# A change to a kernel

A Trainium2 kernel in raw Bass. Each change is traced through the code before it is run; then its result is given, and at the end why.

## The inputs

From the reference program:

~~~python
kernel_name = 'mk_perceiver_d2_seqx_r8_ce5e40'
~~~

The reference program's inputs, by name, type and shape:

~~~text
x: float32 [8, 64, 256]
ctx_2048: float32 [8, 128, 256]
L0_xattn_Wq: float32 [256, 256]
L0_xattn_bq: float32 [256]
L0_xattn_Wkv: float32 [256, 512]
L0_xattn_bkv: float32 [512]
L0_xattn_Wp: float32 [256, 256]
L0_xattn_bp: float32 [256]
L0_attn_Wq: float32 [256, 2048]
L0_attn_Wk: float32 [256, 2048]
L0_attn_Wv: float32 [256, 2048]
L0_attn_Wo: float32 [2048, 256]
L0_attn_lambda_init: float32 [16]
L0_ffn_w_gate: float32 [256, 8]
L0_ffn_w_gate_up: float32 [8, 256, 256]
L0_ffn_w_down: float32 [8, 128, 256]
L0_ffn_w_sh_gate_up: float32 [256, 1024]
L0_ffn_w_sh_down: float32 [512, 256]
L1_xattn_q_w: float32 [256, 2048]
L1_xattn_q_b: float32 [2048]
L1_xattn_k_w: float32 [256, 2048]
L1_xattn_k_b: float32 [2048]
L1_xattn_v_w: float32 [256, 2048]
L1_xattn_v_b: float32 [2048]
L1_xattn_ki_w: float32 [256, 2048]
L1_xattn_ki_b: float32 [2048]
L1_xattn_vi_w: float32 [256, 2048]
L1_xattn_vi_b: float32 [2048]
L1_xattn_o_w: float32 [2048, 256]
L1_xattn_o_b: float32 [256]
L1_xattn_nq_s: float32 [2048]
L1_xattn_nkt_s: float32 [2048]
L1_xattn_nki_s: float32 [2048]
L1_attn_W_latent: float32 [256, 128]
L1_attn_b_latent: float32 [128]
L1_attn_W_d: float32 [256, 2048]
L1_attn_b_d: float32 [2048]
L1_attn_W_proj: float32 [2048, 256]
L1_attn_b_proj: float32 [256]
L1_ffn_Wg: float32 [8, 256]
L1_ffn_w1: float32 [8, 704, 256]
L1_ffn_w3: float32 [8, 704, 256]
L1_ffn_w2: float32 [8, 256, 704]
~~~

## The kernel

This version passes the check below. Parts that the changes do not touch are left out, as marked.

~~~python
from contextlib import ExitStack
import numpy as np
import concourse.bass as bass
from concourse import mybir
ALU = mybir.AluOpType
ACT = mybir.ActivationFunctionType
AX = mybir.AxisListType
F32 = mybir.dt.float32
F32R = mybir.dt.float32r
BF16 = mybir.dt.bfloat16
I16 = mybir.dt.int16
P = 128
D = 256
C2 = D // P
B, T = 8, 64
NT = B * T // P
NTOK = B * T
S = 128
NKT = B
H = 16
HD0 = 16
# ... lines 22 to 27 left out
LN255 = float(np.log(255.0))
RING = 4
SENT = -3.0e38
WA, WB = 768, 512
L0A = (0, 16, 768, 256)
# ... lines 33 to 37 left out
QB, KB, VB, NQ, NK, DB = 0, 16, 32, 48, 64, 80
# ... lines 39 to 50 left out
def build(nc, x_in, ctx_in, w_x0, w_l0a, w_l0f, w_l1p, w_l1x, w_l1a, w_l1f, gates, vecs, rows, ident_in, mask_in, rope_in, rotm_in, wl_in, out):
    with ExitStack() as top:
        def sem(name):
            return top.enter_context(nc.semaphore(name))
        def sb(name, shape, dt=F32, ctx=top):
            return ctx.enter_context(nc.sbuf_tensor(name, shape, dt))
        ps = top.enter_context(nc.psum_tensor("ps", [P, 8, 512], F32))
# ... lines 58 to 67 left out
        ident_bf = sb("ident_bf", [P, P], BF16)
# ... lines 69 to 82 left out
        wb_lo = sb("wb_lo", [P, 2, WB], F32R)
        ctx = sb("ctx", [P, NKT, D])
        soft = sb("soft", [P, 3, 512])
        st, pr = soft[:, 0, :], soft[:, 1:3, :]
        rms = sb("rms", [P, NKT + NT])
        mx = sb("mx", [P, 8])
# ... lines 89 to 94 stand in the diff
        wl = sb("wl", [P, C2, HD])
        wl_hi = sb("wl_hi", [P, C2, HD], F32R)
        wl_lo = sb("wl_lo", [P, C2, HD], F32R)
        loaded = [sem("ctx_loaded"), sem("ident_loaded"), sem("x_loaded"), sem("wkv_loaded"), sem("wqp_loaded"), sem("row_loaded")]
        set_up = sem("set_up")
        passed_pool, passed_pe = sem("passed_pool"), sem("passed_pe")
        ct_t, ct_hi_done, ct_lo_done, wx_split = sem("ct_t"), sem("ct_hi_done"), sem("ct_lo_done"), sem("wx_split")
        consts = sem("consts")
        a_loaded = [sem("a_loaded_0"), sem("a_loaded_1")]
        b_loaded = [sem("b_loaded_0"), sem("b_loaded_1")]
        a_hi, b_hi = sem("a_hi"), sem("b_hi")
        a_split, b_split = sem("a_split"), sem("b_split")
        a_used, b_used = sem("a_used"), sem("b_used")
# ... lines 108 to 114 stand in the diff
        la = {n: sem("la_" + n) for n in ("whi", "wlo", "lt", "lte", "late", "rot", "dve", "kr", "krot", "q", "qe", "s", "se", "sh", "e", "p", "t", "te", "pv", "ohi", "olo")}
        x_ready = sem("x_ready")
        y_done = sem("y_done")
        stored = sem("stored")
        def mm3(o, a, b, start, stop, **kw):
            nc.tensor.matmul(o, a[0], b[0], start=start, stop=False, **kw)
# ... lines 121 to 129 left out
        def apart(eng):
            eng.sem_inc(passed_pool if eng is nc.gpsimd else passed_pe, 1)
        def load_block(sp, n, k, m, src, stage):
            u, a, cols = k % 2, stage[2], stage[2] + stage[3]
            old = not isinstance(n, int) or n >= 2
            if old:
                sp.wait_ge(a_split, n - 1)
                if isinstance(n, int):
                    sp.wait_ge(b_split, n - 1)
            block_of = src[bass.ds(m, 1)].rearrange("a p m -> p (a m)")
            sp.dma_start(raw[:, u, 0:a], block_of[:, 0:a]).then_inc(a_loaded[u], 16)
# ... lines 141 to 150 stand in the diff
        def hi_part(act, part, i, k, stage, stride=2):
            n, u = stride * i + k, k % 2
            old = not isinstance(n, int) or n >= 2
            cols = slice(0, stage[2]) if part == "a" else slice(stage[2], stage[2] + stage[3])
            dst, loaded_, done, used = (wa_hi, a_loaded, a_hi, a_used) if part == "a" else (wb_hi, b_loaded, b_hi, b_used)
            act.wait_ge(loaded_[u], 16 * ((stride // 2) * i + k // 2) + 16)
            if old:
                act.wait_ge(used, n - 1)
            nc.scalar.activation(dst[:, u, 0:cols.stop - cols.start], raw[:, u, cols], ACT.Copy).then_inc(done, 1)
        def lo_part(pool, part, i, k, stage, stride=2):
            n, u = stride * i + k, k % 2
            cols = slice(0, stage[2]) if part == "a" else slice(stage[2], stage[2] + stage[3])
# ... lines 163 to 166 left out
        def next_part(f, eng, i, u, stage, following, lead=1):
            n = 2 * i + u + lead if isinstance(i, int) else 0
            if n < stage[1] or (n == stage[1] and following):
                f(eng, "a", i, stage[0] + u + lead, following if n == stage[1] else stage)
        def peeled(eng, count, step):
            for u in range(2):
                step(0, u)
            with eng.Fori(1, count // 2 - 1) as i:
# ... lines 175 to 178 left out
        def lo_parts(pool, stage, following, lead=1):
            def step(i, u):
                lo_part(pool, "b", i, stage[0] + u, stage)
                next_part(lo_part, pool, i, u, stage, following, lead)
            peeled(pool, stage[1], step)
        LNS = 3
        def ln_dve_stats(dve, n):
# ... lines 186 to 193 left out
            nc.vector.tensor_scalar(vareps[:], mv[:, :, 1], 1e-5, None, ALU.add).then_inc(ln_step, 1)
            dve.wait_ge(ln_pow, n + 1)
            for t in range(NT):
                last = nc.vector.tensor_scalar(xn[:, t, :], x[:, t, :], mv[:, t, 0:1], rstd[:, t:t + 1], ALU.subtract, ALU.mult)
# ... lines 198 to 222 left out
        def ln_act(act, n):
            for j in range(2):
                bank, hi, _ = ln_views(j)
                act.wait_ge(ln_t, 2 * n + j + 1)
                nc.scalar.activation(hi, bank, ACT.Copy).then_inc(ln_hi, 1)
        def twice(off):
            return row[:, off:off + D].unsqueeze(1).broadcast_to([1, 2, D])
        def y_start(off):
            src = twice(off) if off is not None else zero[:, :].broadcast_to([1, 512])
            for k in range(2):
                nc.tensor.matmul(ps[:, 6 + k, :], ones[0:1, :], src, start=True, stop=False, skip_group_check=True)
# ... lines 234 to 239 left out
        def add_y(dve, n, whole):
            for k in range(2):
                dve.wait_ge(*((y_done, n + 1) if k == 0 else whole))
                v = x[:, 2 * k:2 * k + 2, :].rearrange("p t d -> p (t d)")
                nc.vector.tensor_tensor(v, ps[:, 6 + k, :], v, ALU.add).then_inc(x_ready, 1)
            dve.wait_ge(x_ready, 2 * n + 2)
        def flat(ap):
            return ap.rearrange("p a b -> p (a b)")
        mc = ExitStack()
        ct_hi = sb("ct_hi", [P, C2, B * S], F32R, mc)
        ct_lo = sb("ct_lo", [P, C2, B * S], F32R, mc)
        acc = sb("acc", [P, 1536], ctx=mc)
        m0 = ExitStack()
        wx = sb("wx", [P, C2, 1024], ctx=m0)
        wx_hi = sb("wx_hi", [P, C2, 1024], F32R, m0)
        wx_lo = sb("wx_lo", [P, C2, 1024], F32R, m0)
        qf = sb("qf", [P, NT, D], ctx=m0)
        kf = sb("kf", [P, NKT, D], ctx=m0)
        vf = sb("vf", [P, C2, B * S], ctx=m0)
        kres = sb("kres", [P, NKT, D], ctx=m0)
        qs = sb("qs", [P, NT * H], ctx=m0)
        qr = sb("qr", [P, NT * H], ctx=m0)
        ks = sb("ks", [P, NKT * H], ctx=m0)
        kr = sb("kr", [P, NKT * H], ctx=m0)
        vs = sb("vs", [P, C2], ctx=m0)
        vr = sb("vr", [P, C2], ctx=m0)
        q_rep = sb("q_rep", [P, NT, (H + 2) * HW], BF16, m0)
        k_rep = sb("k_rep", [P, NKT, (H + 2) * HW], BF16, m0)
        vti = sb("vti", [P, C2, B * S], BF16, m0)
        vi = sb("vi", [P, NKT, D], BF16, m0)
        qt = sb("qt", [P, 2, NTOK], BF16, m0)
        kt = sb("kt", [P, 2, B * S], BF16, m0)
# ... lines 272 to 279 stand in the diff
        m1 = ExitStack()
        qh = sb("qh", [P, 512], ctx=m1)
        kh = sb("kh", [P, 512], ctx=m1)
        vh = sb("vh", [P, 2, NT, HD], ctx=m1)
        dd = sb("dd", [P, 2, 256], ctx=m1)
        ddt = sb("ddt", [P, 2, P], ctx=m1)
        m1.close()
        m2 = ExitStack()
# ... lines 288 to 298 left out
        m2.close()
        m3 = ExitStack()
        kst = sb("kst", [P, H, B * S], ctx=m3)
        qst = sb("qst", [P, H, NTOK], ctx=m3)
        nqk = sb("nqk", [P, H], ctx=m3)
        m3.close()
        sq = flat(soft[:])
        rq = flat(xn[:, 0:2, :])
        rk = flat(xn[:, 2:4, :]).rearrange("p (g k) -> p g k", g=4)
        m4 = ExitStack()
        qc = sb("qc", [P, B, 2, T], ctx=m4)
        qsn = sb("qsn", [P, B, 2, T], ctx=m4)
# ... lines 311 to 316 left out
        m4.close()
        mc.close()
        mu = ExitStack()
        qn = sb("qn", [P, 2, NTOK], ctx=mu)
        kn = sb("kn", [P, 2, B * S], ctx=mu)
# ... lines 322 to 324 left out
        mu.close()
        def setup_sync(sp):
            sp.dma_start(ctx[:], ctx_in).then_inc(loaded[0], 16)
            sp.dma_start(ident[:], ident_in).then_inc(loaded[1], 16)
            sp.dma_start(wx[:, :, D:3 * D], w_x0[:, :, D:3 * D]).then_inc(loaded[3], 16)
            sp.dma_start(row[:], rows).then_inc(loaded[5], 16)
            sp.dma_start(x[:], x_in).then_inc(loaded[2], 16)
            for k in (0, 3):
                sp.dma_start(wx[:, :, k * D:(k + 1) * D], w_x0[:, :, k * D:(k + 1) * D]).then_inc(loaded[4], 16)
            for dst, src in ((vec, vecs), (mask, mask_in), (rope, rope_in), (gate, gates), (rotm, rotm_in), (wl, wl_in)):
                sp.dma_start(dst[:], src).then_inc(consts, 16)
        CONSTS = 6 * 16
        def clear_idle(eng, buf, signal):
            heads = buf[:, :, 0:H * HW].rearrange("p t (h w) -> p t h w", w=HW)
            eng.memset(heads[:, :, :, 3 * HD0:HW], 0.0).then_inc(signal, 1)
            eng.memset(buf[:, :, H * HW:(H + 2) * HW], 0.0).then_inc(signal, 1)
        def setup_pool(pool):
            nc.gpsimd.memset(ones[:], 1.0).then_inc(set_up, 1)
            nc.gpsimd.memset(zero[:], 0.0).then_inc(set_up, 1)
            nc.gpsimd.memset(neghalf[:], -0.5).then_inc(set_up, 1)
            nc.gpsimd.memset(rnd[:], ROUND).then_inc(set_up, 1)
# ... lines 346 to 353 stand in the diff
            pe.wait_ge(loaded[1], 16)
            for c in range(C2):
                for k in range(NKT):
                    last = nc.tensor.transpose(ps[:, 2 + 2 * c + k // 4, (k % 4) * P:(k % 4 + 1) * P], ctx[:, k, c * P:(c + 1) * P], ident[:])
            last.then_inc(ct_t, 1)
            pe.wait_ge(loaded[5], 16)
# ... lines 360 to 398 left out
        VI_TURN = 1
        def l0x_turn_values(pe):
            pe.wait_ge(x0["vti"], 1)
            for k in range(NKT):
                for c in range(C2):
                    last = nc.tensor.transpose(bank_bf(6 + k // 4)[:, (k % 4) * D + c * P:(k % 4) * D + (c + 1) * P], vti[:, c, k * P:(k + 1) * P], ident_bf[:])
            last.then_inc(x0["vi_t"], 1)
            pe.wait_ge(x0["vi"], 1)
        def l0x_turn(pe, pair, u):
            for t in range(NT):
                nc.tensor.transpose(bank_bf(0)[:, t * P:(t + 1) * P], q_rep[:, t, bass.ds(pair * 2 * HW, P)], ident_bf[:])
# ... lines 410 to 470 stand in the diff
                    last = nc.tensor.transpose(ps[:, 2 + c, t * P:(t + 1) * P], xn[:, t, c * P:(c + 1) * P], ident[:])
            last.then_inc(x0["at_t"], 1)
            y_start(R_BP)
            pe.wait_ge(x0["at_lo"], 1)
            for c in range(C2):
                last = y_add(lambda t: xt(c, t * P, P), (wx_hi[:, c, 3 * D:], wx_lo[:, c, 3 * D:]), c == 1)
            last.then_inc(x0["y"], 1)
        def l0x_pool(pool):
            for k, n in ((2, 1), (0, 2), (3, 3)):
                pool.wait_ge(x0["wx_hi"], n)
                cols = slice(k * D, (k + 1) * D)
                nc.gpsimd.tensor_tensor(wx_lo[:, :, cols], wx[:, :, cols], wx_hi[:, :, cols].bitcast(F32), ALU.subtract).then_inc(wx_split, 1)
            qv = qf[:].rearrange("p t (h e) -> p (t h) e", e=HD0)
            pool.wait_ge(x0["q1"], 1)
# ... lines 485 to 500 stand in the diff
            act.wait_ge(ct_t, 1)
            for c in range(C2):
                last = nc.scalar.activation(ct_hi[:, c, :], flat(ps[:, 2 + 2 * c:4 + 2 * c, :]), ACT.Copy)
            last.then_inc(ct_hi_done, 1)
            act.wait_ge(x0["kb"], 1)
            nc.scalar.activation(kb[:], ps[:, 0, 0:D], ACT.Copy).then_inc(x0["kbe"], 1)
            act.wait_ge(loaded[4], 32)
            for k in (0, 3):
                nc.scalar.activation(wx_hi[:, :, k * D:(k + 1) * D], wx[:, :, k * D:(k + 1) * D], ACT.Copy).then_inc(x0["wx_hi"], 1)
            ln_act(act, 0)
            def values(c):
                act.wait_ge(x0["mm"], (3, 5)[c])
                nc.scalar.activation(vf[:, c, :], flat(ps[:, VBANK[c][0]:VBANK[c][1], :]), ACT.Identity, bias=vec[:, XVB + c:XVB + c + 1]).then_inc(x0["ve"], 1)
            def key_part(r, j, src):
                dst = k_rep[:, 4 * j:4 * j + 4, 0:H * HW].rearrange("p t (h w) -> p t h w", w=HW)[:, :, :, r * HD0:(r + 1) * HD0]
                nc.scalar.activation(dst, src[:, 4 * j:4 * j + 4, :].rearrange("p t (h e) -> p t h e", e=HD0), ACT.Copy).then_inc(x0["k1"] if r == 0 else x0["k2"], 1)
# ... lines 517 to 519 left out
            nc.scalar.activation(flat(qf[:]), flat(ps[:, 0:2, :]), ACT.Copy, scale=0.25).then_inc(x0["qe"], 1)
            for j in range(2):
                act.wait_ge(x0["kd"], j + 1)
                key_part(0, j, kf)
            values(1)
            for j in range(2):
                act.wait_ge(x0["kres"], j + 1)
                key_part(1, j, kres)
# ... lines 528 to 556 stand in the diff
            last.then_inc(x0["at_hi"], 1)
        def l0x_dve(dve):
            c = Count(0)
            step = x0["dve"]
            clear_idle(nc.vector, k_rep, x0["kz"])
            dve.wait_ge(loaded[1], 16)
            nc.vector.tensor_copy(ident_bf[:], ident[:]).then_inc(x0["idbf"], 1)
# ... lines 564 to 566 left out
            for k in range(C2):
                last = nc.vector.tensor_tensor(ct_lo[:, k, :], flat(ps[:, 2 + 2 * k:4 + 2 * k, :]), ct_hi[:, k, :].bitcast(F32), ALU.subtract)
# ... lines 569 to 572 left out
            def amax(src, s):
                nc.vector.tensor_reduce(s, src, AX.X, ALU.max, apply_absolute_value=True).then_inc(step, 1)
                c.up()
            def scale_of(s, r, sem_done):
                dve.wait_ge(step, c.base + c.n)
                nc.vector.tensor_scalar(s, s, 1.0 / 127.0, 1e-8, ALU.mult, ALU.max).then_inc(step, 1)
                dve.wait_ge(step, c.up())
                nc.vector.reciprocal(r, s).then_inc(sem_done, 1)
                if sem_done is step:
                    dve.wait_ge(step, c.up())
            def heads(ap, j):
                return ap[:, 4 * j:4 * j + 4, :].rearrange("p t (h e) -> p (t h) e", e=HD0)
            def per_head(ap, j):
                return ap[:, 4 * H * j:4 * H * (j + 1)].unsqueeze(2).broadcast_to([P, 4 * H, HD0])
            for j in range(2):
                dve.wait_ge(x0["mm"], j + 1)
                dve.wait_ge(x0["kbe"], 1)
                nc.vector.tensor_tensor(kf[:, 4 * j:4 * j + 4, :], ps[:, 2 + 2 * j:4 + 2 * j, :].rearrange("p b (t d) -> p (b t) d", d=D),
                                        kb[:].unsqueeze(1).broadcast_to([P, 4, D]), ALU.add).then_inc(x0["ke"], 1)
# ... lines 592 to 596 left out
            for j in range(2):
                nc.vector.tensor_tensor(heads(kf, j), heads(kf, j), per_head(kr, j), ALU.mult).then_inc(step, 1)
                c.up()
            for j in range(2):
                dve.wait_ge(step, c.n - 1 + j)
                kj = kf[:, 4 * j:4 * j + 4, :].rearrange("p t d -> p (t d)")
                nc.vector.tensor_scalar(kj, kj, ROUND, ROUND, ALU.add, ALU.subtract).then_inc(x0["kint"], 1)
            for j in range(2):
                dve.wait_ge(x0["kint"], j + 1)
                nc.vector.tensor_tensor(heads(kf, j), heads(kf, j), per_head(ks, j), ALU.mult).then_inc(x0["kd"], 1)
            qv = qf[:].rearrange("p t (h e) -> p (t h) e", e=HD0)
            dve.wait_ge(x0["qe"], 1)
            amax(qv, qs[:])
            scale_of(qs[:], qr[:], x0["q1"])
            def key_part(r, j):
                return k_rep[:, 4 * j:4 * j + 4, 0:H * HW].rearrange("p t (h w) -> p t h w", w=HW)[:, :, :, r * HD0:(r + 1) * HD0]
            def by_tile(ap, j):
                return ap[:, 4 * j:4 * j + 4, :].rearrange("p t (h e) -> p t h e", e=HD0)
# ... lines 615 to 619 left out
            for r in range(3):
                for t in range(NT):
                    dst = q_rep[:, t, 0:H * HW].rearrange("p (h w) -> p h w", w=HW)[:, :, r * HD0:(r + 1) * HD0]
                    last = nc.vector.tensor_scalar(dst, qf[:, t, :].rearrange("p (h e) -> p h e", e=HD0), ROUND, ROUND, ALU.add, ALU.subtract)
# ... lines 624 to 631 left out
            for k in range(C2):
                last = nc.vector.tensor_scalar(vf[:, k, :], vf[:, k, :], vr[:, k:k + 1], ROUND, ALU.mult, ALU.add)
            last.then_inc(x0["vr"], 1)
            def turned(pair, u):
                dve.wait_ge(x0["turn"], pair + 1)
                nc.vector.tensor_copy(kt[:, u, :], bank_bf(1)).then_inc(x0["kt"], 1)
            def outputs(pair, u):
                dve.wait_ge(x0["pv"], 8 * pair + 8)
                nc.vector.reciprocal(rs[:], sums[:, u, :]).then_inc(x0["rs"], 1)
                dve.wait_ge(x0["rs"], pair + 1)
                for a in range(2):
# ... lines 643 to 675 stand in the diff
            last.then_inc(x0["at_lo"], 1)
            add_y(dve, 0, (x0["y"], 1))
        N1 = L0A[0]
        def by_batch(ap):
            return ap.rearrange("p (b e k) -> p e b k", e=2, k=T)
        def banks45():
# ... lines 682 to 704 left out
        def l0a_pv(pe, h, u):
# ... lines 706 to 709 left out
            for b in range(B):
# ... lines 711 to 713 left out
            last.then_inc(l0["pv"], 1)
        def l0a_scores(pe, h, u):
# ... lines 716 to 718 left out
            for b in range(B):
# ... lines 720 to 737 left out
        def l0a_pe(pe):
# ... lines 739 to 748 left out
            with pe.Fori(1, H // 2) as i:
# ... lines 750 to 755 left out
        def l0a_pool(pool):
            lo_part(pool, "a", 0, L0A[0], L0A)
            ln_pool(pool, 1)
            lo_part(pool, "a", 0, L0A[0] + 1, L0A)
            lo_parts(pool, L0A, L0F, 2)
        def l0a_act(act):
            hi_part(act, "a", 0, L0A[0], L0A)
            ln_act(act, 1)
            act.wait_ge(l0["lam"], 1)
            nc.scalar.activation(lam[:], ps[:, 3, 0:H], ACT.Exp, scale=-1.0).then_inc(l0["lam"], 1)
            def turned(h):
                act.wait_ge(l0["t"], h + 1)
                nc.scalar.activation(flat(ddt[:]), ps[:, 3, 0:2 * P], ACT.Copy).then_inc(l0["te"], 1)
            def after(h, u):
                act.wait_ge(l0["pv"], h + 1)
                if exists(h, h - 2):
                    act.wait_ge(b_used, h + N1 - 1)
                nc.scalar.activation(by_batch(ot_hi[:, u, 0, :]), banks45(), ACT.Copy).then_inc(l0["ohi"], 1)
            def head(i, u):
# ... lines 775 to 778 left out
                nc.scalar.activation(qh[:], ps[:, 0, :], ACT.Copy).then_inc(l0["qe"], 1)
                act.wait_ge(l0["k"], h + 1)
                nc.scalar.activation(kh[:], ps[:, 1, :], ACT.Copy).then_inc(l0["ke"], 1)
                if exists(h, h - 1):
                    hi_part(act, "b", i, N1 + u - 1, L0A)
                next_part(hi_part, act, i, u, L0A, None)
# ... lines 785 to 787 left out
                nc.scalar.activation(pr[:, u, :], st, ACT.Exp, scale=T ** -0.5).then_inc(l0["e"], 1)
# ... lines 789 to 792 left out
            with act.Fori(1, H // 2 - 1) as i:
# ... lines 794 to 799 left out
            hi_part(act, "b", 0, N1 + H - 1, L0A)
# ... lines 801 to 807 left out
        def l0a_dve(dve):
# ... lines 809 to 811 left out
            for k in range(3):
                if k == 0:
                    nc.vector.tensor_scalar(lam[:], lam[:], 1.0, None, ALU.add).then_inc(l0["dve"], 1)
                elif k == 1:
                    nc.vector.reciprocal(lam[:], lam[:]).then_inc(l0["dve"], 1)
                else:
                    nc.vector.tensor_scalar(lam[:], lam[:], -1.0, None, ALU.mult).then_inc(l0["dve"], 1)
# ... lines 819 to 822 left out
            def head(h, u):
                c = Count(3 + STEPS0 * h)
                dve.wait_ge(a_used, h + N1 + 1)
                if exists(h, h - 2):
                    dve.wait_ge(l0["pv"], h - 1)
                nc.vector.tensor_copy(vh[:, u, :, :].rearrange("p t d -> p (t d)"), ps[:, 2, :]).then_inc(l0["ve"], 1)
                dve.wait_ge(l0["s"], h + 1)
                nc.vector.tensor_tensor(st.rearrange("p (f g k) -> p f g k", f=2, g=4), ps[:, 0:2, 0:256].rearrange("p f (g k) -> p f g k", g=4),
                                        mask[:].unsqueeze(1).unsqueeze(1).broadcast_to([P, 2, 4, T]), ALU.add).then_inc(l0["se"], 1)
                dve.wait_ge(l0["se"], h + 1)
                nc.vector.tensor_reduce(mx[:], groups(st), AX.X, ALU.max).then_inc(l0["dve"], 1)
# ... lines 834 to 836 left out
                nc.vector.tensor_reduce(sm[:], groups(pr[:, u, :]), AX.X, ALU.add).then_inc(l0["dve"], 1)
# ... lines 838 to 840 left out
                nc.vector.tensor_scalar(rc[:, 4:8], rc[:, 4:8], lam[:, bass.ds(h, 1)], None, ALU.mult).then_inc(l0["dve"], 1)
                dve.wait_ge(l0["dve"], c.up())
                nc.vector.tensor_tensor(groups(pr[:, u, :]), groups(pr[:, u, :]), wide(rc[:], 8, T), ALU.mult).then_inc(l0["dve"], 1)
                dve.wait_ge(l0["dve"], c.up())
                assert c.n == STEPS0
                nc.vector.tensor_tensor(dd[:, u, :], pr[:, u, 0:256], pr[:, u, 256:512], ALU.add).then_inc(l0["d"], 1)
# ... lines 847 to 850 left out
            with dve.Fori(1, H // 2) as i:
# ... lines 852 to 861 left out
        def route_act(act, k):
            if k == 0:
                act.wait_ge(consts, CONSTS)
                nc.scalar.activation(gate_hi[:].rearrange("p a b e -> p (a b e)"), gate[:].rearrange("p a b e -> p (a b e)"), ACT.Copy).then_inc(ff["ghi"], 1)
            act.wait_ge(ff["shift"], k + 1)
            nc.scalar.activation(sh[:], sh[:], ACT.Exp).then_inc(ff["e"], 1)
        def route_dve(dve, k):
# ... lines 869 to 888 left out
            nc.vector.tensor_tensor(sel[:], sel[:], sh[:], ALU.mult).then_inc(step, 1)
            dve.wait_ge(step, c.up())
            nc.vector.tensor_reduce(ssum[:], sel[:], AX.X, ALU.add).then_inc(step, 1)
# ... lines 892 to 895 left out
            nc.vector.tensor_tensor(comb[:, 0:8, :].rearrange("p e t -> p t e"), sel[:], wide(ssum[:], NT, 8), ALU.mult).then_inc(ff["comb"], 1)
# ... lines 897 to 904 left out
        def ffn_down(m, u, bank, r0, r1, first, final):
            for t in range(NT):
                o = (h_hi[r0:r1, u, t * P:(t + 1) * P], h_lo[r0:r1, u, t * P:(t + 1) * P])
                last = mm3(ps[:, bank + t // 2, (t % 2) * D:(t % 2 + 1) * D], o, wb(u, 0, D, r0, r1),
                           first and t % 2 == 0, final and t % 2 == 1, skip_group_check=True)
# ... lines 910 to 915 left out
        def ffn_act_hi(act, m, u, nb_used):
            act.wait_ge(ff["h"], m + 1)
            if nb_used is not None:
                act.wait_ge(b_used, nb_used)
            nc.scalar.activation(h_hi[:, u, :], hh[:, u, :], ACT.Copy).then_inc(ff["hhi"], 1)
        def ffn_dve(dve, n, m, u, old):
# ... lines 922 to 925 left out
            nc.vector.tensor_tensor(hh[:, u, :], sg[:, u, :], ps[:, 2 * u + 1, :], ALU.mult).then_inc(ff["h"], 1)
            dve.wait_ge(ff["hhi"], m + 1)
            nc.vector.tensor_tensor(h_lo[:, u, :], hh[:, u, :], h_hi[:, u, :].bitcast(F32), ALU.subtract).then_inc(ff["hlo"], 1)
        def ffn_add(dve, bank, expert, used, xstep):
            dve.wait_ge(b_used, used)
            for t in range(NT):
                last = nc.vector.scalar_tensor_tensor(x[:, t, :], ps[:, bank + t // 2, (t % 2) * D:(t % 2 + 1) * D],
                                                      comb[:, bass.ds(expert, 1), t], x[:, t, :], ALU.mult, ALU.add)
# ... lines 934 to 936 left out
        def l0f_pe(pe):
# ... lines 938 to 953 left out
            with pe.Fori(1, CH0 // 2) as i:
# ... lines 955 to 1007 left out
        def proj_keys(act, m):
# ... lines 1009 to 1011 left out
            nc.scalar.activation(sq[:, 0:1024], kst[:, bass.ds(m, 1), :].rearrange("p a n -> p (a n)"), ACT.Square).then_inc(l1["sqk"], 1)
        def proj_act(act, i, u):
# ... lines 1014 to 1019 left out
            nc.scalar.activation(sq[:, 1024:1536], ps[:, 4 + u, :], ACT.Square, bias=vec[:, bass.ds(m + QB, 1)]).then_inc(l1["sqq"], 1)
            if exists(m, m - 1):
                proj_keys(act, m - 1)
        def proj_acc(dve, m):
            dve.wait_ge(l1["sqk"], m + 1)
            nc.vector.tensor_tensor(acc[:, 0:1024], acc[:, 0:1024], sq[:, 0:1024], ALU.add).then_inc(l1["acck"], 1)
            dve.wait_ge(l1["acck"], m + 1)
        def proj_dve(dve, m, u):
            dve.wait_ge(l1["sqq"], m + 1)
            nc.vector.tensor_scalar(qst[:, bass.ds(m, 1), :].rearrange("p a n -> p (a n)"), ps[:, 4 + u, :], vec[:, bass.ds(m + QB, 1)], nqk[:, bass.ds(m, 1)],
                                    ALU.add, ALU.mult).then_inc(l1["qst"], 1)
# ... lines 1031 to 1033 left out
            nc.vector.tensor_scalar(kst[:, bass.ds(m, 1), :].rearrange("p a n -> p (a n)"), flat(ps[:, 2 * u:2 * u + 2, :]), vec[:, bass.ds(m + KB, 1)], None, ALU.add).then_inc(l1["kst"], 1)
# ... lines 1035 to 1069 left out
        def out_x(pe, h, u):
            pe.wait_ge(l1["olo"], h + 1)
            pe.wait_ge(b_split, h + NX + 1)
            y_add(lambda t: (ot_hi[:, u, 0, t * P:(t + 1) * P], ot_lo[:, u, 0, t * P:(t + 1) * P]), wb(u, 0, D), h is H - 1).then_inc(b_used, 1)
        def within(m):
            return not isinstance(m, int) or 0 <= m < H
        def l1x_pe(pe):
# ... lines 1077 to 1095 left out
            def turn(m, u):
# ... lines 1097 to 1121 left out
        def l1x_pool(pool):
# ... lines 1123 to 1125 left out
            nc.gpsimd.tensor_tensor(nqk[:], vec[:, NQ:NQ + H], vec[:, NK:NK + H], ALU.mult).then_inc(l1["nqk"], 1)
            def proj(i, u):
# ... lines 1128 to 1131 left out
                nc.gpsimd.tensor_tensor(acc[:, 1024:1536], acc[:, 1024:1536], sq[:, 1024:1536], ALU.add).then_inc(l1["accq"], 1)
# ... lines 1133 to 1140 left out
            nc.gpsimd.tensor_tensor(rms[:], rms[:], neghalf[:, 0:1].broadcast_to([P, NKT + NT]), ALU.pow).then_inc(l1["var"], 1)
            pool.wait_ge(l1["rk"], 1)
            def head(m, u):
                if exists(m, m - 2):
                    pool.wait_ge(l1["s"], m - 1)
                nc.gpsimd.tensor_tensor(qn[:, u, :], qst[:, bass.ds(m, 1), :].rearrange("p a n -> p (a n)"), rq, ALU.mult).then_inc(l1["qn"], 1)
            def turn(i, u):
# ... lines 1148 to 1159 left out
        def l1x_act(act):
# ... lines 1161 to 1169 left out
            nc.scalar.activation(rq, ps[:, 4, :], ACT.Copy).then_inc(l1["rk"], 1)
            def exps(m, u):
# ... lines 1172 to 1174 left out
                nc.scalar.activation(pr[:, u, :], st, ACT.Exp, scale=HD ** -0.5).then_inc(l1["e"], 1)
            def turned(h):
                act.wait_ge(l1["t"], h + 1)
                nc.scalar.activation(flat(ptx[:]), ps[:, 2, :], ACT.Copy).then_inc(l1["te"], 1)
            def mixed(h):
# ... lines 1180 to 1182 left out
                nc.scalar.activation(flat(u_hi[:]), flat(ps[:, 3:5, :]), ACT.Copy).then_inc(l1["uhi"], 1)
            def outs(h, u):
# ... lines 1185 to 1187 left out
                nc.scalar.activation(ot_hi[:, u, 0, :], ps[:, 5, :], ACT.Identity, bias=vec[:, bass.ds(h + VB, 1)]).then_inc(l1["ohi"], 1)
            def keys(m, u):
                if exists(m, m - 2):
                    act.wait_ge(l1["s"], m - 1)
                nc.scalar.activation(kn[:, u, :], kst[:, bass.ds(m, 1), :].rearrange("p a n -> p (a n)"), ACT.Copy).then_inc(l1["kn"], 1)
            def turn(i, k):
# ... lines 1194 to 1212 left out
            for u in range(5):
                turn(H // 2 - 1, u)
        STEPS1 = 3
        def l1x_dve(dve):
# ... lines 1217 to 1221 left out
            with dve.Fori(1, H // 2) as i:
# ... lines 1223 to 1226 left out
            nc.vector.tensor_scalar(rms[:], ps[:, 2, 0:NKT + NT], 1.0 / (H * HD), 1e-6, ALU.mult, ALU.add).then_inc(l1["var"], 1)
            dve.wait_ge(l1["var"], 2)
            nc.vector.tensor_tensor(acc[:].rearrange("p (t n) -> p t n", n=P), ident[:].unsqueeze(1).broadcast_to([P, NKT + NT, P]),
                                    rms[:].unsqueeze(2).broadcast_to([P, NKT + NT, P]), ALU.mult).then_inc(l1["diag"], 1)
# ... lines 1231 to 1236 left out
            def scores(m, u):
                c = Count(STEPS1 * m)
                dve.wait_ge(l1["s"], m + 1)
                nc.vector.tensor_tensor(st, ps[:, u, :], rk.rearrange("p g k -> p (g k)"), ALU.mult).then_inc(l1["se"], 1)
                dve.wait_ge(l1["se"], m + 1)
                nc.vector.tensor_reduce(mx[:, 0:4], groups(st, 4), AX.X, ALU.max).then_inc(l1["dve"], 1)
                dve.wait_ge(l1["dve"], c.up())
                nc.vector.tensor_tensor(groups(st, 4), groups(st, 4), wide(mx[:, 0:4], 4, S), ALU.subtract).then_inc(l1["sh"], 1)
            def weights(m, u):
                c = Count(STEPS1 * m + 1)
                dve.wait_ge(l1["e"], m + 1)
                nc.vector.tensor_reduce(sm[:, 0:4], groups(pr[:, u, :], 4), AX.X, ALU.add).then_inc(l1["dve"], 1)
# ... lines 1249 to 1251 left out
                nc.vector.tensor_tensor(groups(pr[:, u, :], 4), groups(pr[:, u, :], 4), wide(rc[:, 0:4], 4, S), ALU.mult).then_inc(l1["p"], 1)
            def mixed(h):
                dve.wait_ge(l1["uhi"], h + 1)
                nc.vector.tensor_tensor(flat(u_lo[:]), flat(ps[:, 3:5, :]), flat(u_hi[:]).bitcast(F32), ALU.subtract).then_inc(l1["ulo"], 1)
            def outs(h, u):
                dve.wait_ge(l1["ohi"], h + 1)
                nc.vector.scalar_tensor_tensor(ot_lo[:, u, 0, :], ps[:, 5, :], vec[:, bass.ds(h + VB, 1)], ot_hi[:, u, 0, :].bitcast(F32), ALU.add, ALU.subtract).then_inc(l1["olo"], 1)
            def turn(m, u):
# ... lines 1260 to 1267 left out
            for m in range(4):
                turn(m, m % 2)
            with dve.Fori(2, H // 2) as i:
                for u in range(2):
                    turn(2 * i + u, u)
            for m in range(H, H + 3):
                turn(m, m % 2)
# ... lines 1275 to 1284 left out
        def l1a_scores(pe, j):
# ... lines 1286 to 1289 left out
            for b in range(B):
# ... lines 1291 to 1301 left out
        def l1a_pv(pe, j, u):
# ... lines 1303 to 1306 left out
            for b in range(B):
                k0 = T * (b % 2)
                last = nc.tensor.matmul(ps[:, 4 + b % 2, (b // 2) * P:(b // 2 + 1) * P], lat[k0:k0 + T, b // 2, :], dtl[k0:k0 + T, b // 2, :], start=True, stop=True)
            last.then_inc(la["pv"], 1)
# ... lines 1311 to 1328 left out
        def l1a_pe(pe):
# ... lines 1330 to 1349 left out
            with pe.Fori(1, H // 4) as i:
# ... lines 1351 to 1364 left out
        def l1a_act(act):
            ln_act(act, 4)
            nc.scalar.activation(flat(wl_hi[:]), flat(wl[:]), ACT.Copy).then_inc(la["whi"], 1)
            act.wait_ge(la["lt"], 1)
            nc.scalar.activation(lt[:], ps[:, 0, :], ACT.Identity, bias=vec[:, LB:LB + 1]).then_inc(la["lte"], 1)
            act.wait_ge(la["lt"], 2)
            nc.scalar.activation(lat[:].rearrange("p t d -> p (t d)"), ps[:, 1, :], ACT.Copy).then_inc(la["late"], 1)
            def after(j, u):
                act.wait_ge(la["t"], j + 1)
                nc.scalar.activation(flat(dtl[:]), ps[:, 2, :], ACT.Copy).then_inc(la["te"], 1)
                act.wait_ge(la["pv"], j + 1)
                if exists(j, j - 2):
                    act.wait_ge(b_used, j + NA - 1)
                for a in range(2):
                    last = nc.scalar.activation(by_batch(ot_hi[:, u, a, :]), banks45f(a), ACT.Copy)
                last.then_inc(la["ohi"], 1)
            def step(i, u):
# ... lines 1382 to 1388 left out
                nc.scalar.activation(pr[:, u, :], st, ACT.Exp, scale=HD ** -0.5).then_inc(la["e"], 1)
# ... lines 1390 to 1393 left out
        def l1a_dve(dve):
            ln_dve(dve, 4)
            dve.wait_ge(la["whi"], 1)
            nc.vector.tensor_tensor(flat(wl_lo[:]), flat(wl[:]), flat(wl_hi[:]).bitcast(F32), ALU.subtract).then_inc(la["wlo"], 1)
            rc_, rs_ = (rope[:, k, :].unsqueeze(1).broadcast_to([P, B, T]) for k in range(2))
# ... lines 1399 to 1401 left out
            nc.vector.tensor_tensor(by(lcos[:]), by(lt[:]), rc_, ALU.mult).then_inc(la["dve"], 1)
            dve.wait_ge(la["rot"], 1)
            nc.vector.tensor_tensor(by(lsin[:]), by(ps[:, 2, :]), rs_, ALU.mult).then_inc(la["dve"], 1)
# ... lines 1405 to 1408 left out
            def queries(j):
                if exists(j, j - 1):
                    dve.wait_ge(la["s"], j)
                for a in range(2):
                    dve.wait_ge(la["q"] if a == 0 else a_used, j + 1 if a == 0 else j + NA + 1)
                    bias = vec[:, bass.ds(2 * j + (DB + a), 1)]
                    nc.vector.scalar_tensor_tensor(qc[:, :, a, :], by(ps[:, a, :]), bias, rc_, ALU.add, ALU.mult)
                    last = nc.vector.scalar_tensor_tensor(qsn[:, :, a, :], by(ps[:, a, :]), bias, rs_, ALU.add, ALU.mult)
# ... lines 1417 to 1423 left out
            def step(j, u):
# ... lines 1425 to 1429 left out
                nc.vector.tensor_tensor(groups(st), groups(ps[:, 3, :]), mask[:].unsqueeze(1).broadcast_to([P, 8, T]), ALU.add).then_inc(la["se"], 1)
                dve.wait_ge(la["se"], j + 1)
                nc.vector.tensor_reduce(mx[:], groups(st), AX.X, ALU.max).then_inc(la["dve"], 1)
# ... lines 1433 to 1435 left out
                nc.vector.tensor_reduce(sm[:], groups(pr[:, u, :]), AX.X, ALU.add).then_inc(la["dve"], 1)
# ... lines 1437 to 1440 left out
                nc.vector.tensor_tensor(groups(pr[:, u, :]), groups(pr[:, u, :]), wide(rc[:], 8, T), ALU.mult).then_inc(la["p"], 1)
            for u in range(2):
                step(u, u)
            with dve.Fori(1, H // 4) as i:
# ... lines 1445 to 1455 left out
        def l1f_pe(pe):
# ... lines 1457 to 1459 left out
            def down(i, k):
                m, u, pair = 2 * CH1 * i + CH0 + k, k % 2, k // CH1
                pe.wait_ge(ff["hlo"], m + 1)
                pe.wait_ge(b_split, m + (NF - CH0) + 1)
                for e, r0, r1, first, final in experts_of(k % CH1):
                    if first:
                        pe.wait_ge(ff["ev"], 4 * i + 2 * pair + e + (CH0 - 1))
                    last = ffn_down(m, u, 4 + 2 * e, r0, r1, first, final)
                last.then_inc(b_used, 1)
            with pe.Fori(0, 2) as i:
# ... lines 1470 to 1475 left out
        def l1f_pool(pool):
            ln_pool(pool, 5)
            with pool.Fori(0, 2) as i:
# ... lines 1479 to 1484 left out
        def l1f_act(act):
            ln_act(act, 5)
            route_act(act, 1)
            with act.Fori(0, 2) as i:
# ... lines 1489 to 1497 left out
        def l1f_dve(dve):
# ... lines 1499 to 1501 left out
            with dve.Fori(0, 2) as i:
# ... lines 1503 to 1505 left out
                    if (k - 1) % CH1 == CH1 // 2 or (k and k % CH1 == 0):
                        e = 2 * (k // CH1) if k % CH1 else 2 * (k // CH1) - 1
                        ffn_add(dve, 4 + 2 * (e % 2), 4 * i + e, m + (NF - CH0), 4 * i + e + (CH0 + 1))
                ffn_add(dve, 6, 4 * i + 3, 2 * CH1 * i + 2 * CH1 + NF, 4 * i + 3 + (CH0 + 1))
        block = top.enter_context(nc.Block())
        @block.sync
# ... lines 1512 to 1518 stand in the diff
        @block.gpsimd
        def _(pool):
# ... lines 1521 to 1526 stand in the diff
            l1a_pool(pool)
            l1f_pool(pool)
        @block.scalar
        def _(act):
            l0x_act(act)
# ... lines 1532 to 1552 left out
def kernel(**inputs):
# ... lines 1554 to 1609 left out
    return r.results[0]["x_out"].reshape(B, T, D)
~~~

## The check

Each version is built for the chip and then run in the instruction-level simulator with its race detector on. The run must end, and the outputs must be finite and agree with the reference within bounds. A version can fail by a data race, a semaphore race, a deadlock, NaN or inf, wrong values, a read of memory that it has not written, or a refusal by the build. The simulator fills memory that was never written with NaN and refuses most reads of bytes that still belong to an earlier tile.

## Change 1, to the kernel above

~~~diff
--- before.py
+++ after.py
@@ -89,6 +89,9 @@
         sm = sb("sm", [P, 8])
         rc = sb("rc", [P, 8])
         lam = sb("lam", [P, H])
+        mo = ExitStack()
+        pti = sb("pti", [P, RING, B * S], I16, mo)
+        mo.close()
         ot_hi = sb("ot_hi", [P, 2, 2, 512], F32R)
         ot_lo = sb("ot_lo", [P, 2, 2, 512], F32R)
         rotm = sb("rotm", [P, P])
@@ -108,7 +111,8 @@
         ln_step, ln_pow, ln_xn, ln_t, ln_hi, ln_lo = (sem(n) for n in ("ln_step", "ln_pow", "ln_xn", "ln_t", "ln_hi", "ln_lo"))
         x0 = {n: sem("x0_" + n) for n in (
             "wx_hi", "kz", "kb", "kbe", "wk_lo", "mm", "qe", "ke", "ve", "dve", "q1", "q2", "vr", "qrep", "kint", "kd", "k1", "kres", "k2", "krep", "idbf", "vti", "vi_t", "vi",
-            "turn", "qt", "kt", "s", "nm", "nb", "e", "t", "pt_dve", "pt_act", "pv", "rs", "out", "y", "at_t", "at_hi", "at_lo")}
+            "turn", "qt", "kt", "s", "nm", "nb", "e", "pt", "pv", "rs", "out", "y", "at_t", "at_hi", "at_lo")}
+        turned_in = [sem("x0_turned_in_%d" % r) for r in range(RING)]
         l0 = {n: sem("l0_" + n) for n in ("lam", "q", "k", "qe", "ke", "ve", "s", "se", "dve", "sh", "e", "d", "t", "te", "pv", "ohi", "olo")}
         ff = {n: sem("ff_" + n) for n in ("lg", "dve", "shift", "e", "comb", "ghi", "glo", "g", "sg", "h", "hhi", "hlo", "ev")}
         l1 = {n: sem("l1_" + n) for n in ("acc0", "nqk", "sqq", "kst", "qst", "sqk", "acck", "accq", "ms", "var", "rk", "diag", "placed", "qn", "kn", "s", "se", "dve", "sh", "e", "p", "t", "te", "u", "uhi", "ulo", "ohi", "olo")}
@@ -141,10 +145,11 @@
             if old:
                 sp.wait_ge(b_split, n - 1)
             sp.dma_start(raw[:, u, a:cols], block_of[:, a:cols]).then_inc(b_loaded[u], 16)
-        def load_stage(sp, src, stage):
+        def load_first(sp, src, stage):
+            for u in range(2):
+                load_block(sp, stage[0] + u, u, u, src, stage)
+        def load_rest(sp, src, stage):
             first, count = stage[0], stage[1]
-            for u in range(2):
-                load_block(sp, first + u, u, u, src, stage)
             with sp.Fori(1, count // 2) as i:
                 for u in range(2):
                     load_block(sp, 2 * i + (first + u), u, 2 * i + u, src, stage)
@@ -272,8 +277,8 @@
         ei = flat(kres[:]).bitcast(I16).rearrange("p (r n) -> p r n", r=RING)
         pt = flat(vf[:]).bitcast(BF16).rearrange("p (r n) -> p r n", r=RING)
         kb = sb("kb", [P, D], ctx=m0)
-        nm = sb("nm", [P, 2], ctx=m0)
-        nb = sb("nb", [P, 2], ctx=m0)
+        nm = sb("nm", [P, 3], ctx=m0)
+        nb = sb("nb", [P, 3], ctx=m0)
         sums = sb("sums", [P, 2, 8], ctx=m0)
         rs = sb("rs", [P, 8], ctx=m0)
         m0.close()
@@ -346,8 +351,6 @@
             clear_idle(nc.gpsimd, q_rep, set_up)
         def bank_bf(b):
             return ps[:, b, :].bitcast(BF16)
-        def bank_i16(b):
-            return ps[:, b, :].bitcast(I16)
         VBANK = ((6, 8), (2, 4))
         def l0x_pe_before(pe):
             pe.wait_ge(loaded[0], 16)
@@ -410,61 +413,42 @@
             for t in range(NKT):
                 last = nc.tensor.transpose(bank_bf(1)[:, t * P:(t + 1) * P], k_rep[:, t, bass.ds(pair * 2 * HW, P)], ident_bf[:])
             last.then_inc(x0["turn"], 1)
-        TL, VL, TURN, OUT = 2, 4, 2, 3
-        EV_ACT = tuple(r for r in range(16) if r % 2 == 0)
-        def shared(i, m, mine, sem_mine, sem_other):
-            q, r = divmod(m, 16)
-            if r in mine:
-                return sem_mine, (i + q) * len(mine) + len([a for a in mine if a <= r])
-            return sem_other, (i + q) * (16 - len(mine)) + len([a for a in range(r + 1) if a not in mine])
-        def copied(i, m):
-            return shared(i, m, EV_ACT, x0["pt_act"], x0["pt_dve"])
+        UNITS, VL, TURN, OUT = NT * H, 5, 2, 4
+        def slot(m):
+            return flat(ps[:, 2 + 2 * (m % 3):4 + 2 * (m % 3), :])
         def exists(i, n):
             return not isinstance(i, int) or n >= 0
-        def l0x_pe_unit(pe, i, m, live=True):
-            n, k, a, t = 16 * i + m, m % 8, (m % 8) // 4, m % 4
-            pair, u = 2 * i + m // 8, (m // 8) % 2
-            if live:
+        def l0x_pe_unit(pe, n):
+            k, a, t, pair, u = n % 8, (n % 8) // 4, n % 4, n // 8, (n // 8) % 2
+            if n < UNITS:
                 if k == 0:
                     pe.wait_ge(x0["qt"], pair + 1)
                     pe.wait_ge(x0["kt"], pair + 1)
-                if exists(i, n - 2):
-                    pe.wait_ge(x0["e"], n - 1)
+                if n >= 3:
+                    pe.wait_ge(x0["e"], n - 2)
                 for j in range(2):
-                    last = nc.tensor.matmul(ps[:, 2 + 2 * (m % 2) + j, :], qt[64 * a:64 * a + 48, u, t * P:(t + 1) * P],
+                    last = nc.tensor.matmul(slot(n)[:, j * 512:(j + 1) * 512], qt[64 * a:64 * a + 48, u, t * P:(t + 1) * P],
                                             kt[64 * a:64 * a + 48, u, j * 512:(j + 1) * 512], start=True, stop=True)
                 last.then_inc(x0["s"], 1)
-            if exists(i, n - TL) and (live or m < TL):
-                pe.wait_ge(x0["e"], n - TL + 1)
-                if exists(i, n - TL - 2):
-                    pe.wait_ge(*copied(i, m - TL - 2))
+            if n >= VL:
+                q, kp = divmod(n - VL, 8)
+                if kp == 0 and q > 0:
+                    pe.wait_ge(x0["out"], q)
+                if k == TURN + 1 and pair + 2 <= H // 2:
+                    pe.wait_ge(x0["qt"], pair + 2)
+                pe.wait_ge(x0["pt"], n - VL + 1)
                 for kk in range(NKT):
-                    last = nc.tensor.transpose(bank_bf(6 + (m - TL) % 2)[:, kk * P:(kk + 1) * P], ei[:, (m - TL) % RING, kk * P:(kk + 1) * P].bitcast(BF16), ident_bf[:])
-                last.then_inc(x0["t"], 1)
-            if exists(i, n - VL):
-                q, kp = divmod(m - VL, 8)
-                if kp == 0 and exists(i, n - VL - 1):
-                    pe.wait_ge(x0["out"], 2 * i + q)
-                if live and k == TURN + 1:
-                    pe.wait_ge(x0["qt"], pair + 2)
-                pe.wait_ge(*copied(i, m - VL))
-                for kk in range(NKT):
-                    last = nc.tensor.matmul(ps[:, 0, 256 + 16 * kp:272 + 16 * kp], pt[:, (m - VL) % RING, kk * P:(kk + 1) * P],
-                                            vi[:, kk, bass.ds((2 * i + q) * 32 + (kp // 4) * HD0, HD0)], start=kk == 0, stop=kk == NKT - 1)
+                    last = nc.tensor.matmul(ps[:, 0, 256 + 16 * kp:272 + 16 * kp], pt[:, (n - VL) % RING, kk * P:(kk + 1) * P],
+                                            vi[:, kk, q * 32 + (kp // 4) * HD0:q * 32 + (kp // 4) * HD0 + HD0], start=kk == 0, stop=kk == NKT - 1)
                 last.then_inc(x0["pv"], 1)
-            if live and k == TURN:
+            if k == TURN and pair + 1 < H // 2:
                 l0x_turn(pe, pair + 1, 1 - u)
         def l0x_pe(pe):
             l0x_pe_before(pe)
-            for m in range(16):
-                l0x_pe_unit(pe, 0, m)
-                if m == VI_TURN:
+            for n in range(UNITS + VL):
+                l0x_pe_unit(pe, n)
+                if n == VI_TURN:
                     l0x_turn_values(pe)
-            with pe.Fori(1, 4) as i:
-                for m in range(16):
-                    l0x_pe_unit(pe, i, m)
-            for m in range(VL):
-                l0x_pe_unit(pe, 4, m, live=False)
             pe.wait_ge(x0["out"], 8)
             for c in range(C2):
                 for t in range(NT):
@@ -485,16 +469,22 @@
             nc.gpsimd.tensor_tensor(qv, qv, qr[:].unsqueeze(2).broadcast_to([P, NT * H, HD0]), ALU.mult).then_inc(x0["q2"], 1)
             pool.wait_ge(x0["vr"], 1)
             nc.gpsimd.tensor_tensor(flat(vti[:]), flat(vf[:]), rnd[:, :].broadcast_to([P, C2 * B * S]), ALU.subtract).then_inc(x0["vti"], 1)
-        def l0x_copy_pt(eng, i, m):
-            n = 16 * i + m
-            act = m % 16 in EV_ACT
-            eng.wait_ge(x0["t"], n + 1)
-            if exists(i, n - RING):
-                eng.wait_ge(x0["pv"], n - RING + 1)
-            if act:
-                nc.scalar.activation(pt[:, m % RING, :], bank_i16(6 + m % 2), ACT.Copy).then_inc(x0["pt_act"], 1)
-            else:
-                nc.vector.tensor_copy(pt[:, m % RING, :], bank_i16(6 + m % 2)).then_inc(x0["pt_dve"], 1)
+        def l0x_pool_units(pool):
+            def unit(n):
+                r = n % RING
+                pool.wait_ge(turned_in[r], (n // RING + 1) * 16)
+                if n >= RING:
+                    pool.wait_ge(x0["pv"], n - RING + 1)
+                nc.gpsimd.tensor_copy(pt[:, r, :], pti[:, r, :]).then_inc(x0["pt"], 1)
+            for n in range(UNITS):
+                unit(n)
+        def l0x_sync(sp):
+            for n in range(UNITS):
+                r = n % RING
+                sp.wait_ge(x0["e"], n + 1)
+                if n >= RING:
+                    sp.wait_ge(x0["pt"], n - RING + 1)
+                sp.dma_start_transpose(pti[:, r, :].rearrange("p (k q) -> p k q", q=P), ei[:, r, :]).then_inc(turned_in[r], 16)
         def l0x_act(act):
             act.wait_ge(loaded[3], 16)
             nc.scalar.activation(wx_hi[:, :, D:3 * D], wx[:, :, D:3 * D], ACT.Copy).then_inc(x0["wx_hi"], 1)
@@ -528,29 +518,21 @@
             def turned(pair, u):
                 act.wait_ge(x0["turn"], pair + 1)
                 nc.scalar.activation(qt[:, u, :], bank_bf(0)[:, 0:NTOK], ACT.Copy).then_inc(x0["qt"], 1)
-            def unit(i, m, live=True):
-                n, k, pair, u = 16 * i + m, m % 8, 2 * i + m // 8, (m // 8) % 2
-                if live:
-                    act.wait_ge(x0["nb"], n + 1)
-                    if exists(i, n - RING):
-                        act.wait_ge(x0["t"], n - RING + 1)
-                    if k == 0 and exists(i, n - 16):
-                        act.wait_ge(x0["out"], pair - 1)
-                    col = (m % 4) * H + (m % 8) // 4
-                    nc.scalar.activation(ei[:, m % RING, :], flat(ps[:, 2 + 2 * (m % 2):4 + 2 * (m % 2), :]), ACT.Exp, bias=nb[:, m % 2:m % 2 + 1],
-                                         scale=qs[:, bass.ds(2 * pair + col, 1)], accum_out=sums[:, u, k:k + 1]).then_inc(x0["e"], 1)
-                if live and k == TURN:
+            def unit(n):
+                k, pair, u = n % 8, n // 8, (n // 8) % 2
+                act.wait_ge(x0["nb"], n + 1)
+                if n >= RING:
+                    act.wait_ge(turned_in[n % RING], (n // RING) * 16)
+                if k == 0 and n >= 16:
+                    act.wait_ge(x0["out"], pair - 1)
+                col = 2 * pair + (n % 4) * H + k // 4
+                nc.scalar.activation(ei[:, n % RING, :], slot(n), ACT.Exp, bias=nb[:, n % 3:n % 3 + 1],
+                                     scale=qs[:, col:col + 1], accum_out=sums[:, u, k:k + 1]).then_inc(x0["e"], 1)
+                if k == TURN and pair + 1 < H // 2:
                     turned(pair + 1, 1 - u)
-                if (m - TL) % 16 in EV_ACT and exists(i, n - TL) and (live or m < TL):
-                    l0x_copy_pt(act, i, m - TL)
             turned(0, 0)
-            for m in range(16):
-                unit(0, m)
-            with act.Fori(1, 4) as i:
-                for m in range(16):
-                    unit(i, m)
-            for m in range(TL):
-                unit(4, m, live=False)
+            for n in range(UNITS):
+                unit(n)
             act.wait_ge(x0["at_t"], 1)
             for c in range(C2):
                 last = nc.scalar.activation(xt_hi[:, c, :], ps[:, 2 + c, :], ACT.Copy, scale=vs[:, c:c + 1])
@@ -643,33 +625,26 @@
                     last = nc.vector.tensor_tensor(xn[:, :, bass.ds(32 * pair + HD0 * a, HD0)], ps[:, 0, 256 + 64 * a:320 + 64 * a].rearrange("p (t e) -> p t e", t=NT),
                                                    rs[:, 4 * a:4 * a + 4].unsqueeze(2).broadcast_to([P, NT, HD0]), ALU.mult)
                 last.then_inc(x0["out"], 1)
-            def unit(i, m, live=True):
-                n, k, pair, u = 16 * i + m, m % 8, 2 * i + m // 8, (m // 8) % 2
-                if live:
+            def unit(n):
+                k, pair, u = n % 8, n // 8, (n // 8) % 2
+                if n < UNITS:
                     dve.wait_ge(x0["s"], n + 1)
-                    nc.vector.tensor_reduce(nm[:, m % 2:m % 2 + 1], flat(ps[:, 2 + 2 * (m % 2):4 + 2 * (m % 2), :]), AX.X, ALU.max, negate=True).then_inc(x0["nm"], 1)
+                    nc.vector.tensor_reduce(nm[:, n % 3:n % 3 + 1], slot(n), AX.X, ALU.max, negate=True).then_inc(x0["nm"], 1)
                     dve.wait_ge(x0["nm"], n + 1)
-                    if exists(i, n - 2):
-                        dve.wait_ge(x0["e"], n - 1)
-                    col = (m % 4) * H + (m % 8) // 4
-                    nc.vector.tensor_scalar(nb[:, m % 2:m % 2 + 1], nm[:, m % 2:m % 2 + 1], qs[:, bass.ds(2 * pair + col, 1)], LN255, ALU.mult, ALU.add).then_inc(x0["nb"], 1)
-                if k == OUT and exists(i, n - 8):
+                    if n >= 3:
+                        dve.wait_ge(x0["e"], n - 2)
+                    col = 2 * pair + (n % 4) * H + k // 4
+                    nc.vector.tensor_scalar(nb[:, n % 3:n % 3 + 1], nm[:, n % 3:n % 3 + 1], qs[:, col:col + 1], LN255, ALU.mult, ALU.add).then_inc(x0["nb"], 1)
+                if k == OUT and pair > 0:
                     outputs(pair - 1, 1 - u)
-                if (m - TL) % 16 not in EV_ACT and exists(i, n - TL) and (live or m < TL):
-                    l0x_copy_pt(dve, i, m - TL)
-                if live and k == TURN:
+                if k == TURN and pair + 1 < H // 2:
                     turned(pair + 1, 1 - u)
             turned(0, 0)
-            for m in range(16):
-                unit(0, m)
-                if m == VI_TURN:
+            for n in range(UNITS + OUT + 1):
+                unit(n)
+                if n == VI_TURN:
                     dve.wait_ge(x0["vi_t"], 1)
                     nc.vector.tensor_copy(vi[:].rearrange("p k d -> p (k d)"), flat(ps[:, 6:8, :]).bitcast(BF16)).then_inc(x0["vi"], 1)
-            with dve.Fori(1, 4) as i:
-                for m in range(16):
-                    unit(i, m)
-            for m in range(OUT + 1):
-                unit(4, m, live=False)
             dve.wait_ge(x0["at_hi"], 1)
             for k in range(C2):
                 last = nc.vector.scalar_tensor_tensor(xt_lo[:, k, :], ps[:, 2 + k, :], vs[:, k:k + 1], xt_hi[:, k, :].bitcast(F32), ALU.mult, ALU.subtract)
@@ -1512,7 +1487,10 @@
         def _(sp):
             setup_sync(sp)
             for src, stage in zip((w_l0a, w_l0f, w_l1p, w_l1x, w_l1a, w_l1f)[:6], (L0A, L0F, L1P, L1X, L1A, L1F)):
-                load_stage(sp, src, stage)
+                load_first(sp, src, stage)
+                if stage is L0A:
+                    l0x_sync(sp)
+                load_rest(sp, src, stage)
             sp.wait_ge(ff["ev"], CH0 + E1)
             sp.dma_start(out, x[:]).then_inc(stored, 16)
             sp.wait_ge(stored, 16)
@@ -1521,6 +1499,7 @@
             setup_pool(pool)
             ln_pool(pool, 0)
             l0x_pool(pool)
+            l0x_pool_units(pool)
             l0a_pool(pool)
             l0f_pool(pool)
             l1x_pool(pool)
~~~

### Trace

1. Hunks in diff order.
 - `pti`, int16 [P, 4, 1024], opened in `mo` and closed just before `ot_hi`.
 - Semaphores: `pt_dve` and `pt_act` become one `pt`; four `turned_in` are added.
 - `load_stage` is split into `load_first` and `load_rest`.
 - `nm`, `nb` grow from 2 to 3 columns.
 - `bank_i16` goes.
 - PE units: score slots become three bank pairs (2-3, 4-5, 6-7), VL goes 4 to 5, OUT goes 3 to 4, the loops are unrolled, and the PE transposes of `ei` go.
 - Pool copies `pti` to `pt`. SP issues DMA transposes `ei` to `pti`.
 - ACT and DVE units lose the `pt` copies; ACT waits on `turned_in`.
 - SP runs `l0x_sync` between the L0A halves; Pool runs `l0x_pool_units`.

2. Space. `pti` is 4 * 1024 * 2 = 8192 bytes per partition; `ot_hi` is 2 * 2 * 512 * 4 = 8192. It reuses the same bytes after `mo.close()`, so only `nm` and `nb` grow, by 4 bytes each before any padding. That is small.

3. Does anything else use `pti`'s bytes meanwhile? The definition of `xt_hi` is left out; it could be a view of `ot_hi`. LN 0 and the q projection precede the first `x0["s"]`, since `qf`, `q_rep` and `qt` depend on them, and DMA 0 waits `e >= 1`. At the end ACT writes `xt_hi` after `at_t`, which follows `out >= 8`, `pv >= 64` and `pt >= 64`. Each Pool read of `pti` is finished by then, and each Pool read waited for its DMA. This closes under either layout.

4. Ring of `ei`, `pti`, `pt`. Trip n=0: SP waits `e >= 1`, Pool waits `turned_in[0] >= 16`, PE waits `pt >= 1`. Trip n=4: ACT waits `turned_in[0] >= 16` before rewriting `ei[0]`; SP waits `e >= 5` and `pt >= 1`; Pool waits `turned_in[0] >= 32` and `pv >= 1`. Trip n=63: ACT waits `turned_in[3] >= 240`, Pool waits 256. Two DMAs never fill one semaphore together, because the next DMA of a slot waits for Pool's copy of the last. The Trainium skill's page on DMA asks for the full 16 and one semaphore per in-flight slot; both hold.

5. Is the transpose legal and right? It is issued from SP (HWDGE), with 2-byte elements, an SBUF destination and 128 partitions. The target `[p, k, q]` matches 128-column blocks used as `pt[:, r, kk * P:(kk + 1) * P]`. The skill names bf16 and fp16 on one path; int16 is the same width. Only SP transposes, so there is no second transposing stream in the printed code. Pool's copy is SBUF to SBUF, int16 to bf16, and values up to 255 are exact. No fault is shown.

6. `pt` lies over `vf`. Pool reads `vf` for `vti` and then writes `pt`. Both go through the same partitions, each core owning its 16, so the cross-core hazard does not arise. `vi` is filled from `vti`, which is a separate buffer.

7. Score slots. Unit 0 uses banks 2-3, unit 1 banks 4-5, unit 2 banks 6-7. `l0x_turn_values` writes 6-7 after unit 1 and waits `x0["vi"] >= 1` before unit 2. Unit 3 returns to 2-3 after `e >= 1`; that exp follows DVE's reduce through `nb`. `nb[n % 3]` is rewritten after `e >= n - 2`. This closes.

8. Deadlock. PE step 5 needs `e >= 3` and `pt >= 1`. Step 13 (q=1, kp=0) needs `out >= 1`; DVE gives it in unit 12, waiting `pv >= 8`, which PE gives at step 12 with unit 7. Last: DVE unit 68 calls `outputs(7)` with `pv >= 64`, given at PE step 68. No cycle. In SP, `load_first` of L0A has no `a_split` wait (n = 0, 1), and `load_rest` follows the 64 transposes, on which no later consumer has a prior claim.

9. Bank 0. It holds the turned queries in `bank_bf(0)[:, 0:NTOK]` (fp32 columns 0-255) and the pv sums in columns 256 up. ACT reads the first part in `turned`; PE writes the second. The guard is `if k == TURN + 1 and pair + 2 <= H // 2: pe.wait_ge(x0["qt"], pair + 2)`. It stands inside `if n >= VL`. At n=11 it waits `qt >= 3` before pv of unit 6, which is good. Is it met for pair 0? Its step is n=3, and 3 >= 5 is false, so it is skipped.

10. Following pair 0: PE step 2 issues `l0x_turn(pe, 1, 1)`. Steps 3 and 4 issue only scores, waiting `e >= 1` and `e >= 2`. Step 5 waits `e >= 3`, issues scores into banks 6-7, waits `pt >= 1`, and writes `ps[:, 0, 256:272]`. ACT's order is exp of unit 2 (making `e` 3), then `turned(1, 1)` reading bank 0, then unit 3. `e >= 3` is met before that read begins. `pt >= 1` comes from Pool unit 0, through DMA 0, through `e >= 1`. The other path, `qt >= 2`, is first waited for at n=8. Nothing orders ACT's read with pv of unit 0. At step 6, `e >= 4` follows ACT's queue past the read.

11. Did the old code have the same hole? Old VL was 4, so the `qt` wait at n=3 was skipped too. But pv of unit 0 waited `copied(0, 0)`, an even unit, thus `pt_act >= 1`. ACT raised it in its unit 2, after `turned(1, ...)`, so ACT's queue order covered the read. The removed copy took that edge away, and Pool's `pt` does not restore it.

12. Can the two overlap in time? Unit 2 waits for DVE's 2048-element `vi` copy, its reduce and the exp, so `pt` 1 can well be ready before `e` 3. Then ACT starts a 512-column copy as PE starts two 512-column matmuls, about 0.43 us warm, followed by pv. ACT's copy takes about 0.2 + 0.43 us, so overlap is plausible. The Trainium skill's PSUM page counts a TensorE write and a ScalarE read in one bank and quadrant as a collision even at disjoint columns.

13. Other bank 0 uses. `outputs(q - 1)` reads after `pv >= 8q`, and PE waits `out >= q` at k=5; ACT's read was already waited for at k=3. Bank 1 is read only by DVE and rewritten after `kt >= pair + 1`. The end writes to banks 2-3 and 6-7 follow `out >= 8`. These close.

14. Weighing: ring, slots, counts and end of loop hold. The one fault is the missing edge in bank 0 between ACT's `qt` copy for pair 1 and PE's first pv. It is a PSUM bank conflict without order, early in the run. The columns are disjoint, so a check by bytes alone would miss it. The forecast is a data race by bank conflict.

Verdict before the run: it fails with a data race (chance of passing: 35 in 100).

### Result

The version failed with a data race.

~~~text
RaceCondition: Single-core race (core 0)
WRITE(vf) without proper synchronization with prior op READ(vf) which is Pool instruction #17, but this WRITE is only synchronized with Pool instructions through #16.
Prior Instruction I-561 :  PL TensorTensor wait:S[x0_vr]>=1 out=[dt.bfloat16@vti_set:[[2048, 128], [1, 2048]]] in=[dt.float32@vf_set:[[2048, 128], [1, 2048]], dt.float32@rnd_set:[[1, 128], [0, 2048]]] op=AluOpType.subtract  update:S[x0_vti]++1
Current Instruction I-563 :  PL TensorCopy wait:S[x0_turned_in_0]>=16 out=[dt.bfloat16@vf_set:[[4096, 128], [1, 1024]]] in=[dt.int16@pti_set:[[4096, 128], [1, 1024]]]  update:S[x0_pt]++1
~~~

## Trying a fix

Pool's subtract I-561 (#17) reads `vf` and raises `x0["vti"]`. The next Pool instruction, I-563, is unit 0's `tensor_copy` into `pt`, which is a view of `vf`. It waits only for `turned_in[0]` at 16. That count follows `e`, `nb` and `s` of unit 0, and PE waits for `vti` only after unit 1, in `l0x_turn_values`. So Pool is known finished only through #16. The added `l0x_pool_units` made Pool the writer of `pt` without this edge. Step 6 dismissed the pair by core ownership. The repair must supply completion of the read; one wait before the first unit covers all slots. The same kind of missing edge stands in bank 0, as steps 9 to 11 found: `n >= VL` skips the `qt` wait at n=3.

~~~diff
--- before.py
+++ after.py
@@ -431,10 +431,10 @@
                                             kt[64 * a:64 * a + 48, u, j * 512:(j + 1) * 512], start=True, stop=True)
                 last.then_inc(x0["s"], 1)
+            if k == TURN + 1 and pair + 2 <= H // 2:
+                pe.wait_ge(x0["qt"], pair + 2)
             if n >= VL:
                 q, kp = divmod(n - VL, 8)
                 if kp == 0 and q > 0:
                     pe.wait_ge(x0["out"], q)
-                if k == TURN + 1 and pair + 2 <= H // 2:
-                    pe.wait_ge(x0["qt"], pair + 2)
                 pe.wait_ge(x0["pt"], n - VL + 1)
                 for kk in range(NKT):
@@ -471,4 +471,5 @@
             nc.gpsimd.tensor_tensor(flat(vti[:]), flat(vf[:]), rnd[:, :].broadcast_to([P, C2 * B * S]), ALU.subtract).then_inc(x0["vti"], 1)
         def l0x_pool_units(pool):
+            pool.wait_ge(x0["vti"], 1)
             def unit(n):
                 r = n % RING
~~~

`vti` reaches 1 when the subtract completes, so every `pt` write then follows that read. PE now waits for `qt` at 2 in step 3; ACT gives it after the exp of unit 2 and the turn from PE step 2, and neither needs anything that PE issues after that wait, so no cycle arises. Neither wait changes a count or space. The remaining risk is a later fault hidden by this early stop, in the left-out lines or in the transposed DMA's layout; the ring's printed edges close. Chance of passing: 82 in 100.

The patched version passed the check.

The pass confirms that the patched version builds and runs clean in the simulator; it was not run on a chip. The `vti` wait supplies the order whose absence the message reports. For this pair it answers the checker; core ownership already keeps the bytes safe on a chip. The moved `qt` wait holds PE in step 3 until ACT has copied; no run tested that hunk alone, so the bank 0 fault is not proven by it.

## Why change 1 failed

The rule comes from the message: program order on Pool does not show the checker that an earlier Pool read is complete; a semaphore wait does. The copy for n=0 writes bytes 0 to 2047 of `vf` in each partition, inside the 8192 bytes that the subtraction reads.

In the earlier passing kernel ACT wrote `pt` unit 0 after `x0["t"] >= 1`. PE raised that at m=2, after its wait on `vti` at m=1.

On a chip this pair alone should do no harm: both operands start at partition 0, so each Q7 core touches its own 16 partitions, and by the Trainium skill's GPSIMD page it starts the next instruction after its share of the last.

The trace in hindsight. The verdict of a data race was right. The cause was wrong: the message names `vf` on Pool, not bank 0. Step 6 decided it. It closed on core ownership, which speaks for the chip but supplies no semaphore edge to the checker. Step 14's "The one fault is the missing edge in bank 0" is false: the missing `vti` wait is another, and it is the one reported.

The bank 0 gap of steps 9 to 11 stands in the printed lines. The patched version closes it by moving the `qt` wait out of `if n >= VL`, so n=3 waits `qt >= 2`. The results neither confirm nor refute that gap as a failure of its own. The overlap in step 12 is an estimate.

To carry over. When a change moves writes of an aliased buffer onto the engine that last read it, find a semaphore wait showing that read complete. The Pool queue's order does not satisfy this checker, even where core ownership protects the chip.
